# A change to a kernel

A Trainium2 kernel in raw Bass. Each change is traced through the code before it is run; then its result is given, and at the end why.

## The inputs

From the reference program:

~~~python
kernel_name = 'mk_cond_seq_d1_seqx_r2_a3c5b6'
~~~

The reference program's inputs, by name, type and shape:

~~~text
x: float32 [2, 2048, 576]
cond_1152: float32 [2, 576]
L0_cond_w_mod: float32 [576, 3456]
L0_cond_b_mod: float32 [3456]
L0_cond_w_qkv: float32 [576, 1728]
L0_cond_b_qkv: float32 [1728]
L0_cond_g_q: float32 [36]
L0_cond_g_k: float32 [36]
L0_cond_w_proj: float32 [576, 576]
L0_cond_b_proj: float32 [576]
L0_cond_w1: float32 [576, 2304]
L0_cond_b1: float32 [2304]
L0_cond_w2: float32 [2304, 576]
L0_cond_b2: float32 [576]
~~~

## The kernel

This version passes the check below. Parts that the changes do not touch are left out, as marked.

~~~python
import concourse.bass as bass
import numpy as np
from concourse import mybir
from collections import namedtuple
from contextlib import ExitStack
F32 = mybir.dt.float32
F32R = mybir.dt.float32r
F16 = mybir.dt.float16
BF16 = mybir.dt.bfloat16
I32 = mybir.dt.int32
ALU = mybir.AluOpType
ACT = mybir.ActivationFunctionType
# ... lines 13 to 15 left out
HD = H // NH
MLP = 4 * H
EPS = 1e-6
# ... lines 19 to 21 left out
KC = KF + 1
CH = 512
TPC = CH // P
NCH = N // CH
NT = N // P
GH = 4
NG = NH // GH
GW = GH * HD
QK = 2 * GH
# ... lines 31 to 38 left out
WS = 64.0
# ... lines 40 to 51 left out
class Start:
# ... lines 53 to 55 left out
    def __init__(self, nc, ctx, keep, place, ps, wq, xhi, x, c, w_mod, b_mod, w_qkv, b_qkv, g_q, g_k, b2, gates_dram):
        sb = lambda n, s, d, at: place("st_" + n, s, d, at)
        sem = lambda n: ctx.enter_context(nc.semaphore("st_" + n))
        self.nc, self.keep, self.ps, self.wq = nc, keep, ps, wq
# ... lines 60 to 75 left out
        later = self.later = [sb(f"later{g}", [P, QK, N // 2], F32, at) for g, at in ((2, 126720), (3, 75520))]
        self.word = [[t[:, i, N // 4:N // 4 + self.COLS] for i in range(self.SLICED)] for t in later]
        self.word_hi = [t[:, QK - 1, N // 4:N // 4 + self.COLS // 2].bitcast(F16) for t in later]
        self.lone = sb("lone", [P, 8], F32, 211040)
        self.lone_mean = sb("lone_mean", [P, 8], F32, 211072)
        self.c_loaded, self.small_loaded, self.b2_loaded = sem("c_loaded"), sem("small_loaded"), sem("b2_loaded")
        self.zeroed, self.exp_ready, self.silu_step, self.silu_ready = sem("zeroed"), sem("silu_exp"), sem("silu_step"), sem("silu_ready")
        self.gain_step, self.ident_zero, self.ident_done = sem("gain_step"), sem("ident_zero"), sem("ident_done")
        self.wm_loaded = [[sem(f"wm{s}_loaded{n}") for n in range(2)] for s in range(2)]
        self.rows_ready, self.rows_taken, self.turned, self.cols_ready = sem("rows_ready"), sem("rows_taken"), sem("turned"), sem("cols_ready")
        self.gates_ready, self.gates_stored = sem("gates_ready"), sem("gates_stored")
        self.mods_stored = sem("mods_stored")
        self.landed = [sem(f"landed{g}") for g in range(self.AHEAD)]
        self.blank, self.mean_ready, self.centred, self.high, self.low = sem("blank"), sem("mean"), sem("centred"), sem("high"), sem("low")
        self.ones_ready, self.stk_ready = sem("ones"), sem("stk_ready")
        self.w_loaded, self.w_sum, self.w_mean, self.w_centred, self.w_high, self.w_low = (
            sem("w_" + n) for n in ("loaded", "sum", "mean", "centred", "high", "low"))
# ... lines 93 to 159 left out
        nc, keep, gain2, bound = self.nc, self.keep, self.gain2, self.bound
# ... lines 161 to 170 left out
    def rows_of(self, pe, s):
        nc, vecs = self.nc, (2, 4)[s]
        tiles = ([self.wm_first[:, k, :] for k in range(KC)],
                 [self.wm_low[:, k, :] for k in range(3)] + [self.wm_mid[:, :], self.wm_tail[:, :]])[s]
        for k in range(KC):
# ... lines 176 to 180 left out
            for bank, c0, c1 in ((6, 0, 512), (7, 512, H)):
                for q in range(vecs):
                    last = nc.tensor.matmul(self.ps[32 * q:32 * q + 32, bank, 0:c1 - c0], self.sT[0:rows, k, :],
                                            tiles[k][0:rows, q * H + c0:q * H + c1], start=(k == 0), stop=(k == KC - 1))
# ... lines 185 to 197 left out
    def take_cols(self, act, s):
        act.wait_ge(self.turned, s + 1)
        vecs, cols = (2, 4)[s], self.keep.cols
        many = lambda ap, ks: ap.rearrange("p (k q b r) -> p q b k r", k=ks, q=vecs, b=B)[:, :, :, :, 0]
        parts = (((self.ps[:, 6, 0:64 * KC], 0, KC),), ((self.ps[:, 6, :], 0, KF), (self.ps[:, 7, 0:P], KF, KC)))[s]
        for v, add in ((0, 0.0), (1, 1.0)):
            for src, k0, k1 in parts:
                last = act.activation(cols[:, :, 2 * s + v, k0:k1], many(src, k1 - k0)[:, s + v, :, :], ACT.Copy, bias=add)
        last.then_inc(self.cols_ready, 1)
    def scale_gates(self, act, free):
        act.wait_ge(free, 3)
        act.wait_ge(self.rows_taken, 2)
        act.activation(self.gate_rows[:, 0, :], self.rows[1][:, 0:H], ACT.Copy, scale=1.0 / WS).then_inc(self.gates_ready, 1)
# ... lines 211 to 214 left out
    def centre(self, dve, g):
# ... lines 216 to 218 left out
        nc.vector.tensor_reduce(mean.rearrange("p (k e) -> p k e", e=8), whole, AX.X, ALU.add).then_inc(self.mean_ready, 1)
        dve.wait_ge(self.mean_ready, g + 1)
        nc.vector.scalar_tensor_tensor(out=whole, in0=bcast(mean.rearrange("p (k e) -> p k e", e=8), 3, HD), scalar=-1.0 / HD, in1=whole,
                                       op0=ALU.mult, op1=ALU.add).then_inc(self.centred, 1)
    def cut_high(self, act, g):
        st, cols = self.stage[g], self.group_cols(g)
        act.wait_ge(self.centred, g + 1)
        act.activation(self.wq[:, 0:KF, cols], st[:, 0:KF, :], ACT.Copy, scale=WS).then_inc(self.high, 1)
    def cut_high_tail(self, act, g):
        st, cols = self.stage[g], self.group_cols(g)
        if g:
            act.wait_ge(self.low, g)
        act.activation(self.wq[0:KT, 8, cols], st[0:KT, KF, :], ACT.Copy, scale=WS)
        act.activation(self.tails[KT:P], st[KT:P, KF, :], ACT.Copy, scale=WS)
        act.wait_ge(self.blank, 1)
        act.activation(self.wq[0:KT + 1, 9, cols], st[0:KT + 1, KC, :], ACT.Copy, scale=WS)
        act.activation(self.bias_hi[96:97], st[96:97, KC, :], ACT.Copy, scale=WS).then_inc(self.high, 1)
    def lower(self, out, src, hi):
        return self.nc.vector.scalar_tensor_tensor(out=out, in0=src, scalar=WS, in1=hi, op0=ALU.mult, op1=ALU.subtract)
    def cut_low(self, dve, g):
        st, cols, wq = self.stage[g], self.group_cols(g), self.wq
# ... lines 240 to 242 left out
        st, cols, wq = self.stage[g], self.group_cols(g), self.wq
        dve.wait_ge(self.high, 2 * g + 2)
        self.lower(wq[KT:P, 8, cols], st[KT:P, KF, :], self.tails[KT:P])
        self.lower(wq[96:97, 9, cols], st[96:97, KC, :], self.bias_hi[96:97]).then_inc(self.low, 1)
    def slice_at(self, G, u, late=0):
        return (G, u - 1 - late) if G in (0, 1) and isinstance(u, int) and 1 <= u - late <= self.SLICED else None
    def sum_word(self, dve, n, i):
        if n or i:
            dve.wait_ge(self.w_mean, n * self.SLICED + i)
        dve.wait_ge(self.w_loaded, 16 * 8 * (n + 1))
        self.nc.vector.tensor_reduce(self.lone[:, :], self.word[n][i][:, 0:2 * GW].rearrange("p (e d) -> p e d", d=HD), AX.X, ALU.add).then_inc(self.w_sum, 1)
    def centre_word(self, pool, n, i):
        m, heads = n * self.SLICED + i, self.word[n][i][:, 0:2 * GW].rearrange("p (e d) -> p e d", d=HD)
        pool.wait_ge(self.w_sum, m + 1)
        if m:
            pool.wait_ge(self.w_centred, m)
        pool.tensor_scalar(self.lone_mean[:, :], self.lone[:, :], 1.0 / HD, None, ALU.mult).then_inc(self.w_mean, 1)
        pool.wait_ge(self.w_mean, m + 1)
        pool.tensor_tensor(heads, heads, bcast(self.lone_mean[:, :], 2, HD), ALU.subtract).then_inc(self.w_centred, 1)
    def high_word(self, act, n, i):
        cols, word, wq = self.group_cols(self.AHEAD + n), self.word[n][i], self.wq
        act.wait_ge(self.w_centred, n * self.SLICED + i + 1)
        if i < KF:
            last = act.activation(wq[:, i, cols], word, ACT.Copy, scale=WS)
        elif i == KF:
            act.activation(wq[0:KT, 8, cols], word[0:KT], ACT.Copy, scale=WS)
            last = act.activation(self.word_hi[n][KT:P], word[KT:P], ACT.Copy, scale=WS)
        else:
            act.wait_ge(self.w_low, n * self.SLICED + i)
            act.activation(wq[0:KT + 1, 9, cols], word[0:KT + 1], ACT.Copy, scale=WS)
            last = act.activation(self.word_hi[n][96:97], word[96:97], ACT.Copy, scale=WS)
        last.then_inc(self.w_high, 1)
    def low_word(self, dve, n, i):
        cols, word, wq = self.group_cols(self.AHEAD + n), self.word[n][i], self.wq
        dve.wait_ge(self.w_high, n * self.SLICED + i + 1)
        if i < KF:
            last = self.lower(wq[:, KF + i, cols], word, wq[:, i, cols])
        elif i == KF:
            last = self.lower(wq[KT:P, 8, cols], word[KT:P], self.word_hi[n][KT:P])
        else:
            last = self.lower(wq[96:97, 9, cols], word[96:97], self.word_hi[n][96:97])
        last.then_inc(self.w_low, 1)
def split_products(xhi, xlo, w, tokens, cols, bias=True):
    for k in range(KF):
        yield xhi[:, k, tokens], w[:, k, cols]
        yield xhi[:, k, tokens], w[:, KF + k, cols]
        yield xlo[:, k, tokens], w[:, k, cols]
    yield xhi[:, KF, tokens], w[:, 8, cols]
    if bias:
        yield xlo[0:97, KF, tokens], w[0:97, 9, cols]
    else:
        yield xlo[:, KF, tokens], w[:, 8, cols]
def attention_mlp(nc, keep, place, x, c, w_mod, b_mod, w_qkv, b_qkv, g_q, g_k, b2, sums_dram, den_dram, rden_dram, mods_dram, out, halves,
                  w_proj, b_proj, w1, b1, w2, gates_dram):
    with ExitStack() as ctx:
        sem = lambda n: ctx.enter_context(nc.semaphore("at_" + n))
        xf = x.rearrange("b n h -> (b n) h")
        GROUPS = B * NG
        TILES = (GROUPS - 1) * NT
# ... lines 302 to 307 stand in the diff
        RAWS, STORED = 10, (4, 4, 2, 2, 2, 2)
        sb = lambda n, s, d, at: place("at_" + n, s, d, at)
        wq = sb("wq", [P, 10, 3 * H], F16, 0)
        xhi = sb("xhi", [P, KC, N], F16, 34560)
        xlo = sb("xlo", [P, KC, N], F16, 55040)
        qk_even = sb("qk_even", [P, QK, N], F16, 75520)
        v32 = sb("v32", [P, 2 * NT, GH, HD], F32, 108288)
        qk_odd = sb("qk_odd", [P, QK, N], F16, 126720)
        stk = sb("stk", [P, 2, TPC, QK, P], F16, 126720)
        sq = sb("sq", [P, TPC, 2 * GW], F32, 143104)
        xc = sb("xc", [P, 2, TPC, QK, HD], F32, 147712)
        p = sb("p", [P, NP, 2 * CH], F32, 159488)
        plo = sb("plo", [P, NP, 2 * CH], F32R, 175872)
        xin = sb("xin", [P, 2 * TPC, H], F32, 159488)
        y = sb("y", [P, TPC, KC * P], F32, 177920)
        aff = sb("aff", [P, 2, CH], F32, 188160)
        v16 = sb("v16", [P, 2, NT, VP], F16, 192256)
        vr = sb("vr", [P, 2, NT, RP], F32R, 196992)
        oT = sb("oT", [VW, CH], F32, 201856)
        tstk = sb("tstk", [P, QK, P], F16, 203904)
        txc = sb("txc", [P, QK, HD], F32, 205952)
        xy = sb("xy", [P, KC * P], F32, 207104)
        nmv = sb("nmv", [P, NT, 2], F32, 209664)
        nrstd = sb("nrstd", [P, 2, NT], F32, 209792)
        tssq = sb("tssq", [P, 2, QK], F32, 209920)
        diag = sb("diag", [P, P], F16, 209984)
        nmax = sb("nmax", [P, 1], F32, 210240)
        mv = sb("mv", [P, TPC, 2], F32, 210272)
        rstd = sb("rstd", [P, 2, TPC], F32, 210304)
        ssq = sb("ssq", [P, 2, 2, TPC * QK], F32, 210336)
        stats = sb("stats", [P, TPC, 2, 6], F32, 210848)
        nstats = stats[:, 0, :, :]
        pgate = keep.gate[:, 16:20]
        qkT = (qk_even, qk_odd)
        ps = ctx.enter_context(nc.psum_tensor("at_ps", [P, 8, 512], F32))
        mm_bank = lambda i: ps[:, i, :]
        acc = ps[:, 4:6, :].rearrange("p a n -> p (a n)")
        row_bank = lambda G: ps[:, 7 if G else 5, :]
        tile_pair = ps[:, 6:8, :].rearrange("p a n -> p (a n)")
        def tile_bank(X, c0, c1):
            return tile_pair[:, bass.ds((X % 2) * CH + c0, c1 - c0)]
        x_loaded = [sem("x_loaded0"), sem("x_loaded1")]
        stats_ready, mv_ready, var_ready, rstd_ready, y_ready = sem("stats"), sem("mv"), sem("var"), sem("rstd"), sem("y")
        xt_ready, aff_ready, xhi_ready, xlo_ready = sem("xt"), sem("aff"), sem("xhi"), sem("xlo")
        qkv_ready, raw_ready = sem("qkv"), sem("raw")
        sq_ready, ssq_ready, msq_ready, hrstd_ready = sem("sq"), sem("ssq"), sem("msq"), sem("hrstd")
        yn_ready, yg_ready, high_ready, low_ready = sem("yn"), sem("yg"), sem("high"), sem("low")
        tq_stored = [sem(f"tq_stored{n}") for n in range(len(STORED))]
        scores_ready, exp_done, plo_ready, pv_done = sem("scores"), sem("exp"), sem("plo"), sem("pv")
        oT_ready, oT_stored = sem("oT"), sem("oT_stored")
        t_mm, t_sq, t_ssq, t_msq, t_rstd, t_yn, t_yg, t_high, t_low, t_stored = (
            sem("t_" + n) for n in ("mm", "sq", "ssq", "msq", "rstd", "yn", "yg", "high", "low", "stored"))
        n_loaded, n_stats, n_mv, n_var, n_rstd = (sem("n_" + n) for n in ("loaded", "stats", "mv", "var", "rstd"))
        n_rows, n_hole, n_scaled, n_hat, n_hi, n_lo, n_turned = (
            sem("n_" + n) for n in ("rows", "hole", "scaled", "hat", "hi", "lo", "turned"))
        w_loaded, w_high, w_low, w_stored = sem("w_loaded"), sem("w_high"), sem("w_low"), sem("w_stored")
        SLICED = NG
        SLICES = Mlp.SLICES
# ... lines 366 to 370 left out
        vh_ready, head_ready, first_head = sem("vh"), sem("head"), sem("first_head")
        g_scores, g_max, g_diag, g_row, g_done = sem("g_scores"), sem("g_max"), sem("g_diag"), sem("g_row"), sem("g_done")
# ... lines 373 to 391 left out
        def _(sp):
            def load_x(t):
                if t >= 2:
                    sp.wait_ge(y_ready, t - 1)
                sp.dma_start(xin[:, (t % 2) * TPC:(t % 2 + 1) * TPC, :],
                             xf[t * CH:(t + 1) * CH, :].rearrange("(i p) n -> p i n", p=P)).then_inc(x_loaded[t % 2], 16)
            def turn_heads(m):
                t, i0, i1, _, n = PARTS[m]
                sp.wait_ge(low_ready, m + 1)
                sp.wait_ge(high_ready, 2 * m + 2)
                for i in range(i0, i1):
# ... lines 403 to 415 left out
            start.load_b2(sp, y_ready)
# ... lines 417 to 424 left out
            for stored, tiles in zip(tq_stored, STORED):
                sp.wait_ge(stored, 16 * tiles)
# ... lines 427 to 481 left out
                if 0 <= i < SLICES:
                    src, half, r0, cols = slices[i]
                    n = src.shape[0]
                    sp.wait_ge(w_low, i + 1)
                    for h, part in enumerate((word_hi, word_lo)):
                        sp.dma_start(half[h, r0:r0 + n, cols].rearrange("p (a n) -> p a n", a=2), part[0:n]).then_inc(w_stored, 16)
                if G == GROUPS - 2 and u == rest.DEN_IN:
                    rest.load_den(sp, 0)
                if G == GROUPS - 2 and u == UNITS - 1:
                    rest.store_rden(sp, 0)
                if G == GROUPS - 1:
                    if u == 0:
                        sp.wait_ge(w_stored, 32 * SLICES + 32)
                    rest.sync_early(sp, u)
                if r is not None:
                    sp.wait_ge(n_lo, r + 2)
                    if r + 1 not in (HAT_FIRST[2], NT):
                        load_hat(r + 1)
                    for part, whole in ((hat_hi, xhi), (hat_lo, xlo)):
                        sp.dma_start_transpose(whole[:, :, r * P:(r + 1) * P], part[hat_in(G, u)[2]]).then_inc(n_turned, 16)
            for G in range(GROUPS):
                for u in range(UNITS):
                    unit(G, u)
            store_sums(GROUPS - 1, UNITS - 1)
            sp.wait_ge(oT_stored, OS * (GROUPS * UNITS + OT))
            rest.sync(sp)
        @block.gpsimd
        def _(pool):
            gate = lambda n: pool.tensor_tensor(pgate[:, n:n + 1], keep.eps[:, 0:1], keep.eps[:, 0:1], ALU.add)
            def head(Hh):
                part, h = (Hh // GH) % 2, Hh % GH
                v = v32[:, part * NT:(part + 1) * NT, h, :]
                pool.wait_ge(pv_done, max(Hh - 1, 0) * NCH * STEPS + 1)
                gate(0)
                pool.tensor_copy(vr[:, Hh % 2, :, 0:HD], v)
                pool.tensor_copy(v16[:, Hh % 2, :, 0:HD], v).then_inc(vh_ready, 1)
                pool.wait_ge(vh_ready, Hh)
                gate(1)
                pool.tensor_tensor(v16[:, Hh % 2, :, RW:VW], v, v16[:, Hh % 2, :, 0:HD], ALU.subtract).then_inc(head_ready, 1)
            def head_of(n, t0, t1):
                v, tiles = v32[:, t0:t1, 0, :], slice(t0, t1)
                pool.wait_ge(raw_ready, RAWS if t1 == NT else 2 * t1 // TPC)
                gate(2)
                pool.tensor_copy(vr[:, 0, tiles, 0:HD], v)
                pool.tensor_copy(v16[:, 0, tiles, 0:HD], v).then_inc(first_head, 1)
                pool.wait_ge(first_head, 2 * n + 1)
                gate(1)
                pool.tensor_tensor(v16[:, 0, tiles, RW:VW], v, v16[:, 0, tiles, 0:HD], ALU.subtract).then_inc(first_head, 1)
            def tile_power(X):
                if X in EPS_BY_POOL:
                    pool.wait_ge(t_ssq, X + 1)
                    pool.tensor_tensor(tssq[:, 1, :], tssq[:, 0, :], keep.head_eps[:, 0:QK], ALU.add).then_inc(t_msq, 1)
                pool.wait_ge(t_msq, X + 1)
                pool.tensor_tensor(tssq[:, 1, :], tssq[:, 1, :], keep.power[:, 0:QK], ALU.pow).then_inc(t_rstd, 1)
            def rstd_of(t):
                pool.wait_ge(mv_ready, t + 1)
                pool.tensor_tensor(rstd[:, 0, :], mv[:, :, 1], keep.eps[:, 0:TPC], ALU.add).then_inc(var_ready, 1)
                pool.wait_ge(var_ready, t + 1)
                pool.tensor_tensor(rstd[:, 1, :], rstd[:, 0, :], keep.power[:, 0:TPC], ALU.pow).then_inc(rstd_ready, 1)
# ... lines 541 to 548 stand in the diff
            pool.memset(keep.ident16[:, :], 0.0).then_inc(start.ident_zero, 1)
            pool.memset(keep.power[:, :], -0.5)
            pool.memset(keep.eps[:, :], EPS)
            pool.memset(keep.head_eps[:, :], HD * EPS * WS * WS)
            pool.memset(keep.ones16[:, :], 1.0).then_inc(start.ident_zero, 1)
            pool.wait_ge(start.ident_zero, 3)
            for m in (keep.ident, keep.ident16):
                last = pool.affine_select(out=m[:, :], in_=m[:, :], compare_op=ALU.not_equal, fill=1.0,
                                          base=0, pattern=[[-1, P]], channel_multiplier=1)
            last.then_inc(start.ident_done, 1)
            rstd_of(0)
# ... lines 560 to 566 stand in the diff
            pool.memset(v16[:, :, :, HD:HD + 1], 1.0)
            pool.memset(vr[:, :, :, HD:HD + 1].bitcast(F32), 1.0).then_inc(start.ones_ready, 1)
            rstd_of(3)
            pool.wait_ge(start.rows_ready, 2)
            for a in range(2):
                pool.memset(stk[:, a, :, 0:GH, 0:1], 0.0)
                pool.memset(stk[:, a, :, GH:QK, 0:1], 1.0)
                pool.memset(stk[:, a, :, :, SW:P], 0.0).then_inc(start.stk_ready, 1)
            power(1)
            head_of(0, 0, NT // 2)
            for m in range(2, len(PARTS)):
                power(m)
            tile_power(0)
            head_of(1, NT // 2, NT)
            for U in range(GROUPS * UNITS):
                G, u = U // UNITS, U % UNITS
                if U == RSTD_IN * UNITS:
                    pool.wait_ge(n_mv, NT + 1)
                    pool.tensor_tensor(nrstd[:, 0, :], nmv[:, :, 1], keep.eps[:, 0:1].broadcast_to([P, NT]), ALU.add).then_inc(n_var, 1)
                    pool.wait_ge(n_var, 1)
                    pool.tensor_tensor(nrstd[:, 1, :], nrstd[:, 0, :], keep.power[:, 0:NT], ALU.pow).then_inc(n_rstd, 1)
                if (G in HAT_GROUPS and u == 0) or (G == HATS_IN and u == LATE_FROM):
                    n = 2 if G > HATS_IN else int(u == LATE_FROM)
                    pool.wait_ge(n_rows, 16 * (1, 3, 4)[n])
                    if n < 2:
                        pool.memset(hat_lo[n][:, H:KC * P], 1.0)
                    pool.tensor_scalar(scale_row[n], scale_row[n], 1.0, None, ALU.add).then_inc(n_hole, 1)
                if U + 1 < TILES:
                    tile_power(U + 1)
                if start.slice_at(G, u):
                    start.centre_word(pool, *start.slice_at(G, u))
                if G == GROUPS - 1:
                    rest.gpsimd_early(pool, u)
                if u % NCH == 2 and U // NCH + 1 < B * NH:
                    head(U // NCH + 1)
            rest.gpsimd(pool)
        @block.scalar
        def _(act):
            def tile_high(X):
                act.wait_ge(t_yg, X + 1)
                act.wait_ge(t_stored, 16 * X + 16)
                act.copy(tstk[:, :, 1:1 + HD], txc[:, :, :]).then_inc(t_high, 1)
            def tile_high_again():
                act.copy(tstk[:, 0:GH, 1 + 2 * HD:SW], txc[:, 0:GH, :])
                act.copy(tstk[:, GH:QK, 1 + HD:1 + 2 * HD], txc[:, GH:QK, :]).then_inc(t_high, 1)
            def tile_v(X, row):
                act.wait_ge(t_mm, X + 1)
                act.activation(v32[:, bass.ds(row, 1), :, :].rearrange("p a h d -> p (a h d)"), tile_bank(X, 2 * GW, 3 * GW),
                               ACT.Copy, scale=1.0 / WS)
            def tile_square(X):
                act.wait_ge(t_low, X + 1)
                act.wait_ge(t_high, 2 * X + 1)
                act.activation(txc[:, :, :].rearrange("p e d -> p (e d)"), tile_bank(X, 0, 2 * GW), ACT.Square).then_inc(t_sq, 1)
            def keep_oT(U):
                act.wait_ge(pv_done, U * STEPS + 1)
                act.wait_ge(oT_stored, (U + 1) * OS)
                act.copy(oT[:, :], acc[0:VW, bass.ds(((U + 1) % 2) * CH, CH)]).then_inc(oT_ready, 1)
            def hat_high(n, r):
# ... lines 625 to 628 left out
            def word_high(i):
                act.wait_ge(w_loaded, 16 * i + 16)
                act.wait_ge(w_stored, 32 * i + 32)
                act.activation(word_hi, word, ACT.Copy, scale=WS).then_inc(w_high, 1)
            def unit(G, u, sliced=False):
# ... lines 634 to 636 left out
                X = U + 1
# ... lines 638 to 682 left out
            def raw(n):
                t, i0, i1 = (n // 2, 2 * (n % 2), 2 * (n % 2) + 2) if n < RAWS - TPC else (NCH - 1, n - RAWS + TPC, n - RAWS + TPC + 1)
                act.wait_ge(qkv_ready, n + 1)
                if t >= 2 and i0 == 0:
                    act.wait_ge(low_ready, t - 1)
                    act.wait_ge(high_ready, 2 * t - 2)
                act.copy(xc[:, t % 2, i0:i1, :, :].rearrange("p i e d -> p i (e d)"), ps[:, i0:i1, 0:2 * GW])
                act.activation(v32[:, t * TPC + i0:t * TPC + i1, :, :].rearrange("p i h d -> p i (h d)"),
                               ps[:, i0:i1, 2 * GW:3 * GW], ACT.Copy, scale=1.0 / WS).then_inc(raw_ready, 1)
            def square(m):
                t, i0, i1, raws, _ = PARTS[m]
                act.wait_ge(raw_ready, raws)
                if m:
                    act.wait_ge(ssq_ready, m)
                act.activation(sq[:, i0:i1, :], xc[:, t % 2, i0:i1, :, :].rearrange("p i e d -> p i (e d)"), ACT.Square).then_inc(sq_ready, 1)
            def high(m):
                t, i0, i1 = PARTS[m][0:3]
# ... lines 700 to 704 left out
                part, heads = stk[:, t % 2, i0:i1, :, :], xc[:, t % 2, i0:i1, :, :]
                act.copy(part[:, :, :, 1:1 + HD], heads).then_inc(high_ready, 1)
                act.copy(part[:, :, 0:GH, 1 + 2 * HD:SW], heads[:, :, 0:GH, :])
                act.copy(part[:, :, GH:QK, 1 + HD:1 + 2 * HD], heads[:, :, GH:QK, :]).then_inc(high_ready, 1)
# ... lines 709 to 738 left out
            start.scale_gates(act, y_ready)
# ... lines 740 to 794 left out
        def _(dve):
            def tile_sum(X):
                dve.wait_ge(t_sq, X + 1)
                nc.vector.tensor_reduce(tssq[:, 0, :], txc[:, :, :], AX.X, ALU.add).then_inc(t_ssq, 1)
                if isinstance(X, int) and X in EPS_BY_POOL:
                    return
                dve.wait_ge(t_ssq, X + 1)
                nc.vector.tensor_scalar_add(tssq[:, 1, :], tssq[:, 0, :], HD * EPS * WS * WS).then_inc(t_msq, 1)
            def tile_normal(X):
                dve.wait_ge(t_rstd, X + 1)
                nc.vector.scalar_tensor_tensor(out=txc[:, :, :], in0=tile_bank(X, 0, 2 * GW).rearrange("p (e d) -> p e d", e=QK), scalar=HD ** 0.5,
# ... lines 806 to 813 left out
            def word_lower(i):
                dve.wait_ge(w_high, i + 1)
                nc.vector.scalar_tensor_tensor(out=word_lo, in0=word, scalar=WS, in1=word_hi, op0=ALU.mult, op1=ALU.subtract).then_inc(w_low, 1)
# ... lines 817 to 830 left out
            def hat_shifted(n, r):
                dve.wait_ge(n_scaled, r + 1)
                nc.vector.scalar_tensor_tensor(out=halved(xy[:, 0:H]), in0=halved(xy[:, 0:H]), scalar=nrstd[:, 1, r:r + 1], in1=shift_row[n],
                                               op0=ALU.mult, op1=ALU.add).then_inc(n_hat, 1)
# ... lines 835 to 837 left out
            def unit(G, u, sliced=False):
# ... lines 839 to 841 left out
                X = U + 1
                tail, fresh = G < GROUPS - 1, G < GROUPS - 2 or (G == GROUPS - 2 and not at_end)
                for s in range(STEPS):
# ... lines 845 to 852 left out
                    if s == 4 and start.slice_at(G, u):
                        start.sum_word(dve, *start.slice_at(G, u))
                    if s == 5 and start.slice_at(G, u, 1):
                        start.low_word(dve, *start.slice_at(G, u, 1))
                    if fresh and s == 4:
                        tile_sum(X)
                    r = stats_row(G, u, s)
                    if r is not None and s % 4 == 0:
                        dve.wait_ge(n_loaded, 16 * r + 16)
                        for h in range(2):
                            last = nc.vector.bn_stats(nstats[:, h, :], xy[:, h * HALF:(h + 1) * HALF])
                        last.then_inc(n_stats, 1)
                    if r is not None and s % 4 == 1:
                        dve.wait_ge(n_stats, r + 1)
                        nc.vector.bn_aggr(nmv[:, r, :], nstats.rearrange("p a b -> p (a b)")).then_inc(n_mv, 1)
                    if hat_in(G, u):
                        phase, r, area = hat_in(G, u)
                        if phase == 0 and s == 1:
                            hat_scaled(area, r)
                        if phase == 0 and s == 3:
                            hat_shifted(area, r)
                        if phase == 1 and s == 1:
                            hat_lower(area, r)
                        if phase == 1 and s == 6:
                            hat_scaled(area, r + 1)
                        if phase == 2 and s == 1:
                            hat_shifted(area, r + 1)
                        if phase == 2 and s == 5:
                            hat_lower(area, r + 1)
                    if sliced and s == 5:
                        word_lower(U - SLICED * UNITS)
                    if G == GROUPS - 2 and isinstance(u, int) and u == rest.INVERT_IN and s == 5:
                        rest.invert_den(dve, 0)
                    if G == GROUPS - 1:
                        rest.vector_early(dve, u, s)
            nc.vector.memset(start.cT[KT:P, KF, :], 0.0).then_inc(start.zeroed, 1)
            nc.vector.memset(wq[KT:P, 9, :], 0.0).then_inc(start.blank, 1)
            nc.vector.memset(xlo[KT:P, KF, :], 1.0)
            nc.vector.memset(tstk[:, 0:GH, 0:1], 0.0)
            nc.vector.memset(tstk[:, GH:QK, 0:1], 1.0)
            nc.vector.memset(tstk[:, :, SW:P], 0.0)
            for n, (s_, credit) in enumerate(((exp_done, 2), (pv_done, 1), (oT_ready, OT), (oT_stored, OS * OT), (g_max, 1),
                                               (t_stored, 16), (t_high, 1), (t_yn, 1), (t_low, 1), (n_mv, 1), (n_lo, 1), (n_turned, 32))):
                nc.vector.memset(keep.gate[:, n:n + 1], 0.0).then_inc(s_, credit)
            nc.vector.memset(keep.gate[:, 22:23], 0.0).then_inc(w_stored, 32)
            rest.credits()
            def stats_of(t):
                dve.wait_ge(x_loaded[t % 2], 16 * (t // 2 + 1))
                if t:
                    dve.wait_ge(mv_ready, t)
                    dve.wait_ge(y_ready, t)
                nc.vector.memset(keep.gate[:, 23:24], 0.0)
                for i in range(TPC):
                    for h in range(2):
                        last = nc.vector.bn_stats(stats[:, i, h, :], xin[:, (t % 2) * TPC + i, h * HALF:(h + 1) * HALF])
                last.then_inc(stats_ready, 1)
                dve.wait_ge(stats_ready, t + 1)
                nc.vector.memset(keep.gate[:, 20:21], 0.0)
# ... lines 911 to 925 stand in the diff
                nc.vector.tensor_tensor(xlo[0:rows, k, t * CH:(t + 1) * CH], aff[0:rows, n % 2, :],
                                        xhi[0:rows, k, t * CH:(t + 1) * CH], ALU.subtract).then_inc(xlo_ready, 1)
            def sum_of(m):
# ... lines 929 to 934 stand in the diff
                heads = xc[:, t % 2, i0:i1, :, :].rearrange("p i e d -> p (i e) d")
                nc.vector.scalar_tensor_tensor(out=heads, in0=heads, scalar=HD ** 0.5, in1=bcast(ssq[:, t % 2, 1, i0 * QK:i1 * QK], 2, HD),
                                               op0=ALU.mult, op1=ALU.mult).then_inc(yn_ready, 1)
                dve.wait_ge(yn_ready, m + 1)
                queries = xc[:, t % 2, i0:i1, 0:GH, :]
                nc.vector.tensor_tensor(queries, queries, bcast(bcast(keep.gain[:, :], 1, GH), 1, i1 - i0), ALU.mult).then_inc(yg_ready, 1)
            def low(m):
                t, i0, i1 = PARTS[m][0:3]
                part = stk[:, t % 2, i0:i1, :, :]
                dve.wait_ge(high_ready, 2 * m + 1)
                for e, at in ((0, 1 + HD), (GH, 1 + 2 * HD)):
                    last = nc.vector.tensor_tensor(part[:, :, e:e + GH, at:at + HD], xc[:, t % 2, i0:i1, e:e + GH, :],
                                                   part[:, :, e:e + GH, 1:1 + HD], ALU.subtract)
                last.then_inc(low_ready, 1)
            start.silu(dve)
            stats_of(0)
            start.centre(dve, 0)
            normalise(0)
# ... lines 953 to 961 stand in the diff
            low_x(1, 1)
            stats_of(2)
            low_x(1, 2)
            low_x(1, 3)
            low_x(1, 4)
            normalise(2)
            sum_of(0)
            stats_of(3)
            low_x(2, 0)
            low_x(2, 1)
            start.cut_low(dve, 1)
            start.cut_low_tail(dve, 1)
            low_x(2, 2)
            low_x(2, 3)
            low_x(2, 4)
            normalise(3)
            normal(0)
            sum_of(1)
            low(0)
            start.bias_gate(dve)
            low_x(3, 0)
            low_x(3, 1)
            low_x(3, 2)
            low_x(3, 3)
            sum_of(2)
            low_x(3, 4)
            normal(1)
            sum_of(3)
            normal(2)
            low(1)
            sum_of(4)
            normal(3)
            sum_of(5)
            low(2)
            normal(4)
            sum_of(6)
            low(3)
            normal(5)
            sum_of(7)
# ... lines 1001 to 1011 stand in the diff
                    with dve.Fori(0, GH * NT) as n:
                        g, h, i = G * GH * NT + n, n // NT, n % NT
                        dve.wait_ge(g_scores, g + 1)
                        nc.vector.tensor_reduce(nmax[:, 0:1], ps[:, 0:NCH, :].rearrange("p a n -> p (a n)"), AX.X, ALU.max,
                                                negate=True).then_inc(g_max, 1)
                        dve.wait_ge(g_max, g + 2)
                        nc.vector.tensor_scalar(diag[:, :], keep.ident16[:, :], nmax[:, 0:1], None, ALU.mult).then_inc(g_diag, 1)
                        dve.wait_ge(g_row, g + 1)
                        nc.vector.tensor_copy(qkT[G % 2][0:1, bass.ds(h, 1), bass.ds(i * P, P)].rearrange("p a n -> p (a n)"),
                                              row_bank(G)[0:1, 0:P]).then_inc(g_done, 1)
                    dve.nop()
                sliced = min(max(SLICES - (G - SLICED) * UNITS, 0), UNITS) if G >= SLICED else 0
                if G <= HAT_GROUPS[1] or G == GROUPS - 1:
                    for u in range(UNITS - 1):
                        unit(G, u)
                elif sliced in (0, UNITS):
                    with dve.Fori(0, UNITS - 1) as u:
                        unit(G, u, sliced > 0)
                else:
                    with dve.Fori(0, sliced) as u:
                        unit(G, u, True)
                    for u in range(sliced, UNITS - 1):
                        unit(G, u)
                unit(G, UNITS - 1, sliced == UNITS)
            rest.vector(dve)
        @block.tensor
        def _(pe):
            def scores(G, U, h, qc, s):
                pe.wait_ge(exp_done, U * STEPS + s + 1)
                qk = qkT[G % 2]
                for a in range(2):
                    last = nc.tensor.matmul(ps[:, 2 * (s % 2) + a, :], qk[0:SW, GH + h, (2 * s + a) * P:(2 * s + a + 1) * P],
                                            qk[0:SW, h, bass.ds(qc * CH, CH)], start=True, stop=True)
                last.then_inc(scores_ready, 1)
            def sums(U, h, s):
                pe.wait_ge(plo_ready, U * STEPS + s + 1)
                for a in range(2):
                    high = p[:, s % NP, a * CH:(a + 1) * CH].bitcast(BF16).rearrange("p (n t) -> p n t", t=2)[:, :, 1]
                    nc.tensor.matmul(acc[0:VW, bass.ds((U % 2) * CH, CH)],
                                     v16[:, h % 2, 2 * s + a, 0:VW], high,
                                     start=(s == 0 and a == 0), stop=False, skip_group_check=True)
                    last = nc.tensor.matmul(acc[0:RW, bass.ds((U % 2) * CH, CH)],
                                            vr[:, h % 2, 2 * s + a, 0:RW],
                                            plo[:, s % NP, a * CH:(a + 1) * CH],
                                            start=False, stop=(s == STEPS - 1 and a == 1), skip_group_check=True)
                last.then_inc(pv_done, 1)
            def tile_products(X, t, G, some):
                ops = list(split_products(xhi, xlo, wq, bass.ds(t * P, P), slice(None)))
                g = G % NG
                if some.start == 0:
                    if isinstance(t, int) and t == 0 and G in (1, 2, 3):
                        pe.wait_ge(*((start.low, 2) if G == 1 else (start.w_low, start.SLICED * (G - 1))))
                    if not isinstance(X, int) or X >= 2:
                        pe.wait_ge(t_yn, X)
                    if G == NG:
                        pe.wait_ge(n_turned, 32 * t + 64)
                for n in some:
                    l, rhs = ops[n]
# ... lines 1070 to 1073 left out
            def turn(t, ks):
                for k in ks:
                    n = t * KC + k
                    if k == 0:
                        pe.wait_ge(y_ready, t + 1)
# ... lines 1079 to 1175 left out
            for G in range(GROUPS):
                with pe.If(pe_unsafe > 0):
                    with pe.Fori(0, GH * NT) as n:
                        g, h, i = G * GH * NT + n, n // NT, n % NT
                        if G == 0:
                            pe.wait_ge(raw_ready, RAWS)
                            for stored, tiles in zip(tq_stored, STORED):
                                pe.wait_ge(stored, 16 * tiles)
# ... lines 1184 to 1219 left out
class Mlp:
# ... lines 1221 to 1237 left out
    def __init__(self, nc, ctx, keep, place, ps, ends, x, sums_dram, den_dram, rden_dram, out, halves, b1, gates_dram):
        sb = lambda n, s, d, at: place("ml_" + n, s, d, at)
        sem = lambda n: ctx.enter_context(nc.semaphore("ml_" + n))
        self.nc, self.keep, self.ps, self.ends = nc, keep, ps, ends
# ... lines 1242 to 1267 left out
        self.held_loaded, self.x_loaded, self.stored = [sem("held_loaded0"), sem("held_loaded1")], sem("x_loaded"), sem("stored")
        self.den_loaded, self.rden_ready, self.rden_stored = sem("den_loaded"), sem("rden"), sem("rden_stored")
        self.added, self.o_ready, self.ohi_ready, self.olo_ready = sem("added"), sem("o"), sem("ohi"), sem("olo")
        self.pair_ready, self.pair_taken, self.x1_ready = sem("pair"), sem("pair_taken"), sem("x1r")
        self.stats_ready, self.mv_ready, self.var_ready, self.rstd_ready, self.y_ready, self.x1b_ready = (
            sem("stats"), sem("mv"), sem("var"), sem("rstd"), sem("y"), sem("x1b"))
        self.xt_ready, self.aff_ready, self.xhi_ready, self.xlo_ready = (
            sem("xt"), sem("aff"), sem("xhi"), sem("xlo"))
        self.up_ready, self.gelu_done, self.hhi_ready, self.hlo_ready, self.out_ready = (
            sem("up"), sem("gelu"), sem("hhi"), sem("hlo"), sem("outr"))
        self.gates_loaded, self.b1_loaded = sem("gates_loaded"), sem("b1_loaded")
        self.blank, self.wp_loaded, self.w1_loaded, self.w2_loaded = sem("blank"), sem("wp_loaded"), sem("w1_loaded"), sem("w2_loaded")
        self.first_stats, self.first_mv, self.first_var, self.first_rstd, self.first_y = (
            sem("first_stats"), sem("first_mv"), sem("first_var"), sem("first_rstd"), sem("first_y"))
# ... lines 1282 to 1384 left out
        last = self.CHUNKS - 1
# ... lines 1386 to 1389 left out
    def gpsimd_early(self, pool, u):
# ... lines 1391 to 1393 left out
        if u in self.NORMAL_IN:
            i = self.NORMAL_IN[u]
            pool.wait_ge(self.first_mv, i + 1)
            pool.tensor_tensor(self.rstd[:, 0, i:i + 1], self.mv[:, i, 1:2], self.keep.eps[:, 0:1], ALU.add).then_inc(self.first_var, 1)
            pool.wait_ge(self.first_var, i + 1)
            pool.tensor_tensor(self.rstd[:, 1, i:i + 1], self.rstd[:, 0, i:i + 1], self.keep.power[:, 0:1], ALU.pow).then_inc(self.first_rstd, 1)
    def gpsimd(self, pool):
        pool.wait_ge(self.gates_loaded, 16)
        for J in range(self.CHUNKS):
            if J:
                pool.wait_ge(self.mv_ready, J)
                pool.tensor_tensor(self.rstd[:, 0, :], self.mv[:, :, 1], self.keep.eps[:, 0:TPC], ALU.add).then_inc(self.var_ready, 1)
# ... lines 1406 to 1409 left out
            pool.wait_ge(self.y_ready, J + 1)
            for i in range(TPC):
                row = self.x1[:, (J % 2) * TPC + i, :]
                last = pool.tensor_tensor(row, row, self.gates[:, J // NCH, 2, :], ALU.add)
# ... lines 1414 to 1434 left out
    def scalar(self, act):
        def gelu(J, f):
# ... lines 1437 to 1439 left out
            act.activation(self.g32[:, f % 2, :], self.up_bank(f), ACT.Gelu_apprx_tanh, bias=self.b1col[:, f:f + 1],
                           scale=1.0 / WS).then_inc(self.gelu_done, 1)
# ... lines 1442 to 1451 left out
    def add_o(self, dve, J, k):
        dve.wait_ge(self.held_loaded[k % 2], 16 * (self.per_chunk[k % 2] * J + self.so_far[k]))
        self.nc.vector.tensor_tensor(self.total(k), self.total(k), self.slot[:, k % 2, 1, :], ALU.add).then_inc(self.added, 1)
# ... lines 1455 to 1464 left out
    def vector_early(self, dve, u, s):
# ... lines 1466 to 1481 left out
        if u in self.NORMAL_IN:
# ... lines 1483 to 1493 left out
            if s == 5:
# ... lines 1495 to 1499 left out
                if i == TPC - 1:
                    last.then_inc(self.y_ready, 1)
        if u == self.TURN_IN and s in self.LOW_X_AT:
            self.low_x(dve, 0, self.LOW_X_AT[s])
        if u == self.TURN_IN + 1 and s == 0:
            self.low_x(dve, 0, KF)
# ... lines 1506 to 1509 left out
    def add_part(self, dve, J, i, r, after):
        row = self.x1[:, (J % 2) * TPC + i, :]
        dve.wait_ge(self.pair_taken, r + 1)
        self.nc.vector.tensor_tensor(row, row, self.part[:, i % 2, :], ALU.add).then_inc(after, 1)
    def low_x(self, dve, J, k):
        dve.wait_ge(self.xhi_ready, J * KC + k + 1)
        self.nc.vector.tensor_tensor(self.xlo[:, k, :], self.aff[:, k % 2, :], self.xhi[:, k, :], ALU.subtract).then_inc(self.xlo_ready, 1)
    def vector(self, dve):
        nc, keep = self.nc, self.keep
# ... lines 1519 to 1521 left out
        def last_residual(J, i, r):
            for half in range(2):
# ... lines 1524 to 1528 left out
                nc.vector.tensor_tensor(row, row, part, ALU.add).then_inc(self.out_ready, 1)
        def project(J, r0):
# ... lines 1531 to 1550 left out
            last.then_inc(self.y_ready, 1)
# ... lines 1552 to 1557 left out
        def down(J, r0, turn):
            dve.wait_ge(self.x1b_ready, J + 1)
            for i in range(TPC):
# ... lines 1561 to 1564 left out
                if turn:
                    for k in self.WITH_DOWN[i]:
                        self.low_x(dve, J + 1, k)
# ... lines 1568 to 1583 left out
    def turn_y(self, pe, J, ks):
        pe.wait_ge(self.y_ready, J + 1)
# ... lines 1586 to 1614 left out
        nc, keep, ends = self.nc, self.keep, self.ends
# ... lines 1616 to 1691 left out
class Keep:
    def __init__(self, ctx, nc):
# ... lines 1694 to 1696 left out
        self.power = sb("power", [P, TPC * QK], F32)
        self.eps = sb("eps", [P, TPC], F32)
        self.head_eps = sb("head_eps", [P, TPC * QK], F32)
# ... lines 1700 to 1703 left out
        self.cols = sb("cols", [P, B, 4, KC], F32)
def dit_block(nc, x, c, w_mod, b_mod, w_qkv, b_qkv, g_q, g_k, w_proj, b_proj, w1, b1, w2, b2, out, o_dram, gates_dram):
# ... lines 1706 to 1712 left out
    with ExitStack() as ctx:
        keep = Keep(ctx, nc)
        def place(name, shape, dtype, at):
            with ExitStack() as one:
                if at:
                    one.enter_context(nc.sbuf_tensor(name + "_below", [P, at // 4], F32))
                return one.enter_context(nc.sbuf_tensor(name, shape, dtype))
# ... lines 1720 to 1738 left out
~~~

## The check

Each version is built for the chip and then run in the instruction-level simulator with its race detector on. The run must end, and the outputs must be finite and agree with the reference within bounds. A version can fail by a data race, a semaphore race, a deadlock, NaN or inf, wrong values, a read of memory that it has not written, or a refusal by the build. The simulator fills memory that was never written with NaN and refuses most reads of bytes that still belong to an earlier tile. The race detector takes semaphore waits and drains, with what follows from them, as order. Queue order serves between TensorE's matmuls and transposes, except in the row-tile case below; on another engine it does not order a compute instruction's write after an earlier compute instruction's read, whatever the distance. It also counts as data races, when nothing orders them, two engines on one PSUM bank and 32-partition quadrant, reads included; two matmuls from different row tiles of one tiling mode into one bank and quadrant; and two Pool instructions in which different Q7 cores both read or both write the same 16 partitions, the cores being counted from each operand's start partition. A wait on an engine's compute instruction covers its earlier compute instructions. Most reads of SBUF or PSUM bytes last written under another tensor's name are refused, padding included.

## Change 1, to the kernel above

~~~diff
--- before.py
+++ after.py
@@ -302,6 +302,7 @@
         STATS_IN, RSTD_IN, HATS_IN = NG - 4, NG - 3, NG - 2
         LATE_FROM = 9
         HOLE = 11 * P
+        SINGLES_FROM = 4
         EPS_BY_POOL = range(UNITS // 2 + 2, UNITS + 2)
         HAT_GROUPS, HAT_FIRST, HAT_TRIPLES, HAT_SPLIT = (HATS_IN, HATS_IN + 1), (0, 6, 10), (5, 3), 3
         PARTS = ((0, 0, 4, 2, 0), (1, 0, 4, 4, 1), (2, 0, 2, 5, 2), (2, 2, 4, 6, 3), (3, 0, 1, 7, 4), (3, 1, 2, 8, 4), (3, 2, 3, 9, 5), (3, 3, 4, 10, 5))
@@ -541,8 +542,9 @@
             def power(m):
                 t, i0, i1 = PARTS[m][0:3]
                 cols = slice(i0 * QK, i1 * QK)
-                pool.wait_ge(ssq_ready, m + 1)
-                pool.tensor_tensor(ssq[:, t % 2, 1, cols], ssq[:, t % 2, 0, cols], keep.head_eps[:, cols], ALU.add).then_inc(msq_ready, 1)
+                if m < SINGLES_FROM:
+                    pool.wait_ge(ssq_ready, m + 1)
+                    pool.tensor_tensor(ssq[:, t % 2, 1, cols], ssq[:, t % 2, 0, cols], keep.head_eps[:, cols], ALU.add).then_inc(msq_ready, 1)
                 pool.wait_ge(msq_ready, m + 1)
                 pool.tensor_tensor(ssq[:, t % 2, 1, cols], ssq[:, t % 2, 1, cols], keep.power[:, cols], ALU.pow).then_inc(hrstd_ready, 1)
             pool.memset(keep.ident[:, :], 0.0).then_inc(start.ident_zero, 1)
@@ -560,7 +562,8 @@
             for k in range(KC):
                 pool.wait_ge(aff_ready, k + 1)
                 pool.tensor_copy(xhi[:, k, 0:CH], aff[:, k % 2, :]).then_inc(xhi_ready, 1)
-            rstd_of(1)
+                if k == 1:
+                    rstd_of(1)
             rstd_of(2)
             power(0)
             pool.wait_ge(start.low, 2)
@@ -911,15 +914,16 @@
                 for i in range(TPC):
                     last = nc.vector.bn_aggr(mv[:, i, :], stats[:, i, :, :].rearrange("p a b -> p (a b)"))
                 last.then_inc(mv_ready, 1)
-            def normalise(t):
+            def normalise(t, tiles=range(TPC)):
                 dve.wait_ge(rstd_ready, t + 1)
                 if t:
                     dve.wait_ge(xt_ready, t * KC)
-                for i in range(TPC):
+                for i in tiles:
                     for c0, c1, at in ((0, H, 0), (KF * P, H, H)):
                         last = nc.vector.tensor_scalar(y[:, i, at:at + c1 - c0], xin[:, (t % 2) * TPC + i, c0:c1], mv[:, i, 0:1],
                                                        rstd[:, 1, i:i + 1], ALU.subtract, ALU.mult)
-                last.then_inc(y_ready, 1)
+                if TPC - 1 in tiles:
+                    last.then_inc(y_ready, 1)
             def low_x(t, k):
                 n, rows = t * KC + k, P if k < KF else KT
                 dve.wait_ge(xhi_ready, n + 1)
@@ -929,6 +933,9 @@
                 t, i0, i1 = PARTS[m][0:3]
                 dve.wait_ge(sq_ready, m + 1)
                 nc.vector.tensor_reduce(ssq[:, t % 2, 0, i0 * QK:i1 * QK], sq[:, i0:i1, :].rearrange("p i (e d) -> p i e d", e=QK), AX.X, ALU.add).then_inc(ssq_ready, 1)
+                if m >= SINGLES_FROM:
+                    dve.wait_ge(ssq_ready, m + 1)
+                    nc.vector.tensor_scalar_add(ssq[:, t % 2, 1, i0 * QK:i1 * QK], ssq[:, t % 2, 0, i0 * QK:i1 * QK], HD * EPS * WS * WS).then_inc(msq_ready, 1)
             def normal(m):
                 t, i0, i1 = PARTS[m][0:3]
                 dve.wait_ge(hrstd_ready, m + 1)
@@ -953,9 +960,14 @@
             start.cut_low(dve, 0)
             start.cut_low_tail(dve, 0)
             stats_of(1)
-            for k in range(KC):
-                low_x(0, k)
-            normalise(1)
+            low_x(0, 0)
+            low_x(0, 1)
+            normalise(1, (0, 1))
+            low_x(0, 2)
+            normalise(1, (2,))
+            low_x(0, 3)
+            low_x(0, 4)
+            normalise(1, (3,))
             start.centre(dve, 1)
             start.gains(dve)
             low_x(1, 0)
@@ -1001,11 +1013,11 @@
             low(4)
             normal(6)
             low(5)
-            tile_sum(0)
             dve.wait_ge(start.gain_step, 4)
             dve_unsafe = dve.value_load(keep.unsafe[0:1, 0:1], min_val=0, max_val=1)
             normal(7)
             low(6)
+            tile_sum(0)
             low(7)
             for G in range(GROUPS):
                 with dve.If(dve_unsafe > 0):
~~~

### Trace

1. The hunks in order.
   - `SINGLES_FROM = 4` is a Python constant.
   - `power(m)` on Pool performs the epsilon add, with its `ssq_ready` wait and `msq_ready` increment, only for m below 4.
   - `rstd_of(1)` moves into the Pool `xhi` loop after k = 1. It touches `mv`, `rstd`, `var_ready` and `rstd_ready`.
   - `normalise` takes a tile list and increments `y_ready` only when tile 3 is in it.
   - `sum_of(m)` on VectorE adds epsilon into `ssq[:, t % 2, 1, ...]` for m >= 4 and increments `msq_ready`.
   - `low_x(0, k)` and `normalise(1, ...)` are interleaved on VectorE.
   - `tile_sum(0)` moves from after `low(5)` to after `low(6)`.

2. Could the earlier `rstd_of(1)` overwrite `rstd` while chunk 0 reads it? It starts with `pool.wait_ge(mv_ready, 2)`. The second `mv_ready` increment belongs to `stats_of(1)`, which first executes `dve.wait_ge(y_ready, t)` with t = 1. That value comes from the last instruction of `normalise(0)`, so the reads of `rstd[:, 1, :]` are complete. On VectorE, `stats_of(1)` precedes `low_x(0, 0)` and needs no `xhi` copy, so Pool's wait after k = 1 can be met. The `mv_ready` wait closes this one.

3. Does splitting `normalise(1)` break a count or form a cycle?
   - The calls use tiles (0, 1), (2,) and (3,). Only the last contains TPC - 1 = 3, so `y_ready` gains exactly one, reaching 2. A wait on that instruction covers the earlier VectorE writes.
   - The first call needs `rstd_ready` 2 and `xt_ready` 5. Pool gives the first after two `xhi` copies, with no dependence on `low_x(0, 2)`.
   - `xt_ready` 5 is all the transposes of chunk 0. The ACT lines that drain them into the two-slot `aff` are left out. If the last transpose waits for the drain of k = 2, slot 0 must have been released by `low_x(0, 0)`, already issued. Even a drain of k = 3 needs only `low_x(0, 1)`, also issued.
   - Nothing printed asks for `xlo_ready` 3 before this point, so no cycle is shown.

4. Are the tile operands preserved across the split? `xin[:, 4:8, :]` is reloaded by chunk 3, whose `load_x(3)` waits for `y_ready` 2, now raised after tile 3. `mv` is next rewritten by `stats_of(2)`, which waits for `y_ready` 2. Both slices stay intact until the last partial call is done.

5. Does moving `tile_sum(0)` starve Pool? Pool runs `power(7)`, then `tile_power(0)`, then `head_of(1, ...)`. `power(7)` needs `sum_of(7)`, which comes before `normal(5)` or after it but well ahead of the moved call. `normal(7)` needs only `hrstd_ready` 8, raised by `power(7)`. `low(6)` needs `high_ready` 13, fed by `normal(6)`. None needs `t_ssq`. The exact ACT order of `tile_square(0)` among the `high` calls is left out, but either order is served by work already issued.

6. Are the new operands in `sum_of` sound? For m = 4, t = 3, i0 = 0, i1 = 1, the add reads `ssq[:, 1, 0, 0:8]` and writes `ssq[:, 1, 1, 0:8]`. Both are fp32 SBUF under the same name, legal for VectorE. The reduction is completed through `dve.wait_ge(ssq_ready, 5)`, which matters because the Trainium skill's VectorE page says the DRAIN does not make a same-engine read after write safe. The old slot-1 value was read by `normal(1)`, whose first operation is awaited by `dve.wait_ge(yn_ready, 2)`. The data operands close.

7. What does `msq_ready` count now? Pool contributes for m = 0, 1, 2, 3, and VectorE for m = 4, 5, 6, 7. Pool still executes `pool.wait_ge(msq_ready, m + 1)`. The totals agree at 8, so no wait asks for more than is added. The remaining question is whether increment 4 always comes from Pool's m = 3 add.

8. The VectorE order near the hand-over is `sum_of(3)`, `normal(2)`, `low(1)`, `sum_of(4)`, `normal(3)`.
   - `sum_of(3)` raises `ssq_ready` to 4 and lets Pool issue its m = 3 add, which will increment `msq_ready`.
   - `normal(2)` waits for `hrstd_ready` 3. This proves Pool finished `power(2)`, hence `msq_ready` = 3, and says nothing of `power(3)`.
   - `low(1)` waits for `high_ready` 3, a matter of part 1.
   - `sum_of(4)` waits for `sq_ready` 5 and its own `ssq_ready` 5, then increments `msq_ready`.
   - The first VectorE wait that proves Pool's m = 3 work is `dve.wait_ge(hrstd_ready, 4)` in `normal(3)`, after that increment.

9. Could ACT or TensorE supply the missing order? `square(4)` waits for `raw_ready` 7 and `ssq_ready` 4. The latter is raised by VectorE before Pool's add, so it gives no edge. Pool raises only `msq_ready` and `hrstd_ready` in `power(3)`. The printed consumer of `hrstd_ready` 4 is `normal(3)`, and a `high(3)` depending on that result cannot precede `square(4)`, as VectorE reaches `normal(3)` only after `sum_of(4)`. Pool's next call, `power(4)`, needs `ssq_ready`'s successor through VectorE's increment and publishes nothing earlier. No ordering path remains.

10. Run the crossing with numbers. `msq_ready` stands at 3. Pool has its m = 3 add outstanding and then waits for 4. VectorE's m = 4 add may make the value 4 first. Pool's pow on `ssq[:, 0, 1, 16:32]` then starts without proof that its own add into those bytes has completed. The wait for 4 can be met by either engine's increment, even if normal timing makes Pool win.

11. Later counts: `normal(3)` proves all four Pool increments before `sum_of(5)`, and VectorE's own increments are separated by `ssq_ready` waits and intervening `hrstd_ready` waits. The ambiguity is confined to the hand-over between m = 3 and m = 4. The existing `t_msq` hand-over differs: `tile_normal(X)` waits for `t_rstd` before a subsequent tile's sum.

12. The moves of `rstd_of(1)`, the split normalisation and `tile_sum(0)` close on printed waits. The shared `msq_ready` does not: two unordered increments can meet Pool's wait for 4. The possible unsafe read of `ssq` is a consequence of that ambiguous wait, so a semaphore race ranks ahead of a data race. The forecast is a refusal by the semaphore race check.

Verdict before the run: it fails with a semaphore race (chance of passing: 6 in 100).

### Result

The version failed with a semaphore race.

~~~text
SemaphoreRace: DVE (I-6876) increments semaphore 115:at_msq from 4 to 5 and is not ordered after Pool (I-1868)'s wait for it >= 4, which can be met by Pool (I-1866) (incremented it to 4) and also by this update: on hardware the wait may pass after either.
~~~

## Trying a fix

Step 10 found it, on the order worked out in step 8: DVE I-6876 is the m = 4 add in `sum_of` (`at_msq` 4 to 5), Pool I-1866 the m = 3 add, and I-1868 Pool's wait for 4. VectorE needs proof of Pool's fourth increment first.

~~~diff
--- before.py
+++ after.py
@@ -935,4 +935,5 @@
                 nc.vector.tensor_reduce(ssq[:, t % 2, 0, i0 * QK:i1 * QK], sq[:, i0:i1, :].rearrange("p i (e d) -> p i e d", e=QK), AX.X, ALU.add).then_inc(ssq_ready, 1)
                 if m >= SINGLES_FROM:
+                    dve.wait_ge(msq_ready, m)
                     dve.wait_ge(ssq_ready, m + 1)
                     nc.vector.tensor_scalar_add(ssq[:, t % 2, 1, i0 * QK:i1 * QK], ssq[:, t % 2, 0, i0 * QK:i1 * QK], HD * EPS * WS * WS).then_inc(msq_ready, 1)
~~~

At m = 4 the new wait puts VectorE's increment after all four Pool increments that Pool's wait counted. It cannot starve: `normal(2)` has proved `power(2)`, and `sum_of(3)` has released `power(3)`. For m = 5 to 7 VectorE waits for its own earlier increments. No count or space changes. The remaining risk is a second fault in the moved `rstd_of(1)`, split `normalise(1)` or moved `tile_sum(0)`, where some lines are left out. Chance of passing: 88 in 100.

The patched version passed the check.

The pass confirms that `dve.wait_ge(msq_ready, m)` cures the race in the simulator; the patched version was not run on a chip. At m = 4 VectorE's add may no longer run before Pool's m = 3 add. For m = 5 to 7 the wait adds no order, since VectorE's own `ssq_ready` wait already covers its earlier increments. The moved calls passed together and were not tested alone. No other place to mend shows.

## Why change 1 failed

The rule behind the message: an update that could also meet a wait is a race when it is ordered neither after that wait nor after the increments that the wait counted. In the passing kernel Pool alone raised `msq_ready`, in queue order with its own waits.

On a chip the wait could pass early. Whether the pow would read stale `ssq` is unclear: the Trainium skill's GPSIMD page says each core goes on after its own share, and both operations use the same partitions. Not run.

The trace in hindsight. The forecast was right, by the right cause. Steps 7 to 10 decided it, and step 10 named the wait for 4 with both possible increments.

Step 9 is loosely worded where it says `power(4)` "needs `ssq_ready`'s successor through VectorE's increment": for m >= 4 Pool skips the `ssq_ready` wait and takes only `msq_ready` 5, and it is VectorE that waits for `ssq_ready` 5 before that increment. The conclusion stands. Step 5 leaves `sum_of(7)` "before `normal(5)` or after it"; the printed order is after.

Step 3 rested on left-out ACT lines for draining `aff`, step 5 on the left-out ACT order, and step 9 partly on left-out lines of `high`. The patched version keeps the `rstd_of(1)` move, the split `normalise` and the moved `tile_sum(0)` and passed, which settles the doubts of steps 3 and 5 for the simulator only. Step 9's doubt is settled by the message, which finds the missing order.

To carry over. When part of a producer's work moves to another engine but keeps its semaphore, check at the hand-over that the new engine's first increment is ordered after the consumer's wait for the old engine's last one, or after the increments which that wait counted. Matching totals do not show that.
